# A change to a kernel

A Trainium2 kernel in raw Bass. Each change is traced through the code before it is run; then its result is given, and at the end why.

## The inputs

From the reference program:

~~~python
kernel_name = 'mk_adaln_d1_jaxref_r8_2c10f5'
~~~

The reference program's inputs, by name, type and shape:

~~~text
L0_attn_hidden_states: float32 [16, 256, 128]
L0_attn_Wq: float32 [256, 128]
L0_attn_Wk: float32 [256, 128]
L0_attn_Wv: float32 [128, 128]
L0_attn_Wo: float32 [128, 128]
L0_ffn_Ws: float32 [128, 8]
L0_ffn_bs: float32 [8]
L0_ffn_W1: float32 [8, 128, 512]
L0_ffn_b1: float32 [8, 512]
L0_ffn_W2: float32 [8, 512, 128]
L0_ffn_b2: float32 [8, 128]
L0_c: float32 [16, 128]
L0_wmod: float32 [128, 768]
~~~

## The kernel

This version passes the check below. Parts that the changes do not touch are left out, as marked.

~~~python
import concourse.bass as bass
from concourse import mybir
from contextlib import ExitStack
def adaln_block_kernel(
    nc: bass.Bass,
    x: bass.AP,
    wqk: bass.AP,
    wv: bass.AP,
    wo: bass.AP,
    ws: bass.AP,
    bs: bass.AP,
    w1: bass.AP,
# ... lines 13 to 18 left out
):
# ... lines 20 to 22 left out
    i32 = mybir.dt.int32
# ... lines 24 to 26 left out
    AX = mybir.AxisListType
    P = 128
    NTOK, D = x.shape
    NB = c.shape[0]
    SEQ = NTOK // NB
    NT = NTOK // P
# ... lines 33 to 35 left out
    UT = 4
    UTOK = UT * P
    UNITS = NT // UT
    BK = 64
    NE = ws.shape[1]
# ... lines 41 to 45 left out
    EPS_DEN = 2e-12
    ROW = 2 * D + NE
    NC = 8
    NXG = 5
    NOB = 3
# ... lines 51 to 56 stand in the diff
    W2 = 132
    rows = nc.dram_tensor("token_rows", (NTOK, ROW), fp32).ap()
    modrow = nc.dram_tensor("mod_rows", (4, NB * D), fp32).ap()
    ctx = ExitStack()
    with ctx:
        def sb(name, shape, dt):
            return ctx.enter_context(nc.sbuf_tensor(name, shape, dt))
        def sem(name):
            return ctx.enter_context(nc.semaphore(name))
        xall = sb("xall", [P, NT, D], fp32)
# ... lines 67 to 70 left out
        wqk_sb = sb("wqk_sb", [P, 4, P], fp32)
        wv_sb = sb("wv_sb", [P, 2, PAIRS * HD], fp32)
        wo_sb = sb("wo_sb", [P, D], fp32)
        ident = sb("ident", [P, P], fp32)
        ones_f = sb("ones_f", [P, P], fp32)
        mask = sb("mask", [P, 2, BK], fp32)
        half_neg = sb("half_neg", [P, UT], fp32)
# ... lines 78 to 82 left out
        stats1 = sb("stats1", [P, UT, 6], fp32)
        mom1 = [sb(f"mom1_{p}", [P, UT, 2], fp32) for p in range(2)]
        vare1 = sb("vare1", [P, UT], fp32)
        rstd1 = [sb(f"rstd1_{p}", [P, UT], fp32) for p in range(2)]
        xn1 = sb("xn1", [P, UT, D], fp32)
# ... lines 88 to 103 left out
        iota_i = area_f[:, taken[0]:taken[0] + CT + CAP].bitcast(i32)
        own2 = area_f[:, taken[0] + CT + CAP:taken[0] + CT + CAP + P].rearrange("p (h e c) -> p h e c", h=2, e=NE)
        area_b = area[:, :, :, :].rearrange("p a h t -> p (a h t)")
        p_all = area_f[:, 0:NTOK // 2]
        p_odd = area_f[:, NTOK // 2:NTOK // 2 + NACT]
        pr_rep = area_f[:, NTOK:NTOK + NTOK // 2].rearrange("p (t e c) -> p t e c", t=NT, e=NE)
        hits = area_b[:, 4 * NTOK - NTOK // 2:4 * NTOK]
        signs = area_b[:, 3 * NTOK:3 * NTOK + NACT]
# ... lines 112 to 125 left out
        head_i = sb("head_i", [P, 1], i32)
        head_odd = sb("head_odd", [P, 1], i32)
        head_m = sb("head_m", [P, 2], fp32)
        csum = sb("csum", [P, 4], fp32)
        xc1 = sb("xc1", [P, UT, D], fp32)
        row_i = sb("row_i", [P, 1], i32)
# ... lines 132 to 148 left out
        last_stats = sb("last_stats", [P, 2, 6], fp32)
        last_mom = sb("last_mom", [P, 2, 2], fp32)
        last_vare = sb("last_vare", [P, 2], fp32)
        last_rstd = sb("last_rstd", [P, 2], fp32)
# ... lines 153 to 158 stand in the diff
        sm = sb("sm", [P, NT], fp32)
        rsm = sb("rsm", [P, NT], fp32)
        pr = sb("pr", [P, NE, NT], fp32)
        pr_te = sb("pr_te", [P, NT, NE], fp32)
        cnt = sb("cnt", [P, 1], fp16)
        cnt_s = sb("cnt_s", [P, 1], fp16)
        reached = sb("reached", [P, NE * NC], fp32)
        steps_up = sb("steps_up", [P, 1], fp32)
        delta = sb("delta", [P, 1], i32)
        next_base = sb("next_base", [P, 2], i32)
        base = sb("base", [P, 2], i32)
        digits = sb("digits", [P, len(SHIFTS)], i32)
        part_i = sb("part_i", [P, 1], i32)
        fold = sb("fold", [P, NE * NC], fp16)
        fold_s = sb("fold_s", [P, NE * NC], fp16)
        own = sb("own", [P, NE * NC], fp32)
# ... lines 175 to 179 left out
        after = sb("after", [P, P], bf16)
        slot = sb("slot", [P, CT], fp32)
        slot_i = sb("slot_i", [P, CAP], mybir.dt.int16)
        pick = sb("pick", [P, 2, 4, 2 * NT + 1], bf16)
        pick_t = sb("pick_t", [P, 4, P], bf16)
        at_block = sb("at_block", [P, 1], i32)
        block_first = sb("block_first", [P, 1], fp32)
        n_tile = sb("n_tile", [P, 2, 2], bf16)
        first = sb("first", [P, 2, 2], fp32)
        begun = sb("begun", [P, 4, CAP], bf16)
        low = sb("low", [P, 2, CT, P], bf16)
        inside = sb("inside", [P, NE, CT], fp32)
        idx = sb("idx", [P, NE, CT], i32)
# ... lines 193 to 199 stand in the diff
        s_x1t = sem("second_unit_loaded")
        s_wa = sem("projection_weights_loaded")
        s_wb = sem("output_weights_loaded")
        s_wf = sem("ffn_weights_loaded")
# ... lines 204 to 251 left out
        s_mol = sem("last_moments_ready")
# ... lines 253 to 262 left out
        s_h2t = sem("h2_t_ready")
        s_lgp = sem("logits_psum")
        s_lg = sem("logits_ready")
        s_cb = sem("routing_consts_ready")
# ... lines 267 to 280 stand in the diff
        s_cnt = sem("counted")
        s_cns = sem("signs_summed")
        s_tot = sem("totals_psum")
        s_rch = sem("reached_counted")
# ... lines 285 to 314 left out
        NX = 3
# ... lines 316 to 332 left out
        def _(eng):
# ... lines 334 to 339 left out
            eng.dma_start(wqk_sb[:, :, :], wqk.rearrange("p (g m) -> p g m", g=4)).then_inc(s_wa, 16)
            eng.dma_start(wv_sb[:, :, :], wv.rearrange("p (a m) -> p a m", a=2)).then_inc(s_wa, 16)
            eng.dma_start(xall[:, UT:2 * UT, :], xv[:, UT:2 * UT, :]).then_inc(s_x1t, 16)
            eng.dma_start(wo_sb[:, :], wo).then_inc(s_wb, 16)
            eng.dma_start(ws_sb[:, :], ws).then_inc(s_wb, 16)
            eng.dma_start(bs_sb[:, :], bs.unsqueeze(0).broadcast_to([P, NE])).then_inc(s_wb, 16)
            eng.wait_ge(s_x, 16)
            for n in range(NX - 1):
                t0, t1 = (2 * UT + k * (NT - 2 * UT) // (NX - 1) for k in (n, n + 1))
                eng.dma_start(xall[:, t0:t1, :], xv[:, t0:t1, :]).then_inc(s_x, 16)
# ... lines 350 to 354 left out
            for n, t in enumerate((ga_sb, cb_sb, sb_sb)):
                eng.dma_start(t[:, :, :].rearrange("p b d -> p (b d)"),
                              modrow[n, :].unsqueeze(0).broadcast_to([P, NB * D])).then_inc(s_bc, 16)
# ... lines 358 to 371 left out
            def store_gate(v, bb):
                b = v * 2 + bb
                eng.dma_start(rows[bass.ds(b * SEQ, SEQ), D:2 * D],
                              modrow[3, bass.ds(b * D, D)].unsqueeze(0).broadcast_to([SEQ, D])).then_inc(s_gbrow, 16)
# ... lines 376 to 392 left out
        def _(eng):
# ... lines 394 to 396 left out
            nc.gpsimd.memset(ident[:, :], 0.0).then_inc(s_k0, 1)
# ... lines 398 to 412 left out
            eng.dma_start(b2_sb[:, :, :].rearrange("p e d -> p (e d)"),
                          b2.rearrange("e d -> (e d)").unsqueeze(0).broadcast_to([P, NE * D])).then_inc(s_bias, 16)
            def routing_constants():
# ... lines 416 to 446 left out
                nc.gpsimd.tensor_tensor(fold[:, :], ident[:, 0:P // 2], ident[:, P // 2:P], ALU.add).then_inc(s_ci, 1)
                eng.wait_ge(s_ci, 3)
                nc.gpsimd.tensor_scalar(fold_s[:, :], fold[:, :], -0.5, None, ALU.mult)
                nc.gpsimd.affine_select(out=before32[:, :], in_=blk32[:, :], compare_op=ALU.is_gt, fill=0.0, base=0,
                                        pattern=[[1, P]], channel_multiplier=-1).then_inc(s_cb, 1)
            def rstd(n, s_mo, s_ve, s_rs, mom, vare, rs):
# ... lines 453 to 455 left out
                nc.gpsimd.tensor_scalar(vare, mom[:, :, 1], EPS_LN, None, ALU.add).then_inc(s_ve, 1)
# ... lines 457 to 462 left out
            def residual_add(v, bb):
                eng.wait_ge(s_x1o[bb], 16 * v + 16)
                eng.wait_ge(s_ga, 2 * v + bb + 1)
                t0 = v * UT + 2 * bb
                nc.gpsimd.tensor_tensor(x1[bb][:, :, :], gated[:, :, :], xall[:, bass.ds(t0, 2), :], ALU.add)\
                    .then_inc(s_x1, 1)
            def modulate2(v, bb):
# ... lines 470 to 473 left out
                nc.gpsimd.tensor_tensor(h2c[:, :, :], xn2[:, :, :],
                                        cb_sb[:, bass.ds(b, 1), :].broadcast_to([P, 2, D]), ALU.mult).then_inc(s_h2c, 1)
                eng.wait_ge(s_h2c, n + 2)
                nc.gpsimd.tensor_tensor(h2[bb][:, :, :], h2c[:, :, :],
                                        sb_sb[:, bass.ds(b, 1), :].broadcast_to([P, 2, D]), ALU.add).then_inc(s_h2, 1)
            def normalise1(u, par):
                eng.wait_ge(s_rs1, u + 1)
                wait(eng, s_htp, u)
                per_token = lambda t: t.unsqueeze(2).broadcast_to([P, UT, D])
                nc.gpsimd.tensor_tensor(xc1[:, :, :], xall[:, bass.ds(u * UT, UT), :], per_token(mom1[par][:, :, 0]),
                                        ALU.subtract).then_inc(s_xc1, 1)
                eng.wait_ge(s_xc1, u)
                k = nc.gpsimd.tensor_tensor(xn1[:, :, :], xc1[:, :, :], per_token(rstd1[par][:, :]), ALU.mult)
# ... lines 487 to 489 left out
            def unit(u, par, first, last):
                v = u - 1
                if not last:
                    normalise1(u + 1, 1 - par)
                if first:
# ... lines 495 to 497 left out
                if not first:
# ... lines 499 to 501 left out
                    modulate2(v, 0)
                    rstd2_of(v, 1)
                    modulate2(v, 1)
                if not (isinstance(u, int) and u >= UNITS - 2):
# ... lines 506 to 512 stand in the diff
            eng.wait_ge(s_vel, 1)
            nc.gpsimd.tensor_tensor(last_rstd[:, :], last_vare[:, :], half_neg[:, 0:2], ALU.pow).then_inc(s_rsl, 1)
            def gather(e, j0=0, j1=CT):
                if j0 == 0 and e >= NXG:
# ... lines 517 to 523 left out
            def scatter(e):
                if e:
                    eng.wait_ge(s_sc, 16 * CT * e)
                for j in range(CT):
                    eng.wait_ge(s_o, CT * e + j + 1)
                    eng.indirect_dma_start(out=out[:, :],
                                           out_offset=bass.IndirectOffsetOnAxis(ap=idx[:, e, j:j + 1].bitcast(u32), axis=0),
                                           in_=o_sb[e % NOB][:, j, :], in_offset=None, compute_op=ALU.add)\
# ... lines 532 to 558 left out
        def _(eng):
            eng.dma_start(xall[:, 0:UT, :], x.rearrange("(t p) d -> p t d", p=P)[:, 0:UT, :]).then_inc(s_x, 16)
            eng.wait_ge(s_c, 16)
            nc.scalar.activation(c_exp[:, :], c_sb[:, :], ACT.Exp, scale=-1.0).then_inc(s_mod[0], 1)
            eng.wait_ge(s_const, 1)
            for p in range(2):
                k = nc.scalar.activation(v_bd[p][:, :, :, :].rearrange("p j r d -> p (j r d)")
                                         .rearrange("p (a b) -> p a b", b=P),
                                         ones_f[:, :].unsqueeze(1).broadcast_to([P, 16, P]), ACT.Copy, scale=0.0)
            k.then_inc(s_vz, 1)
            def q_copy(u, g, par):
                eng.wait_ge(s_qp, 2 * u + g + 1)
                nc.scalar.activation(q_sb[par][g], ps[:, B_FR if g else B_F2, :], ACT.Copy).then_inc(s_q, 1)
# ... lines 572 to 585 left out
            def v_copies(u, par):
                eng.wait_ge(s_vp, u + 1)
                for rows_of, at in ((slice(BK, P), HD + 1), (slice(0, BK), 0)):
                    k = nc.scalar.activation(v_bd[par][rows_of, :, :, at:at + HD].rearrange("p j r d -> p (j r) d"),
                                             ps[rows_of, B_F2, :].rearrange("p (a d) -> p a d", d=HD), ACT.Copy)
# ... lines 591 to 605 left out
            def h2_copy(v, bb, bank=B_PO):
                eng.wait_ge(s_h2p, 2 * v + bb + 1)
                nc.scalar.activation(h2_t[:, :], ps[:, bank, 0:SEQ], ACT.Copy).then_inc(s_h2t, 1)
# ... lines 609 to 613 left out
            def unit(u, par, first, last):
                v = u - 1
                square2(u, 0)
                if not first and not (isinstance(u, int) and u == 1):
# ... lines 618 to 623 left out
                if not last:
# ... lines 625 to 628 left out
                if not first:
                    h2_copy(v, 0)
                if not last:
                    q_copy(u + 1, 0, 1 - par)
                    k_copy(u + 1, 1 - par)
                square(u, 1, 1, 0)
                square(u, 1, 1, 1)
# ... lines 636 to 659 stand in the diff
                with nc.allow_low_precision(reason="whole numbers up to 2048 are exact in float16"):
# ... lines 661 to 667 stand in the diff
                eng.wait_ge(s_ptk, h + 1)
                nc.scalar.activation(pick_t[:, h:4:2, 0:P - 1],
                                     ps[:, PRE_BANK[h], 0:2 * P].rearrange("p (a q) -> p a q", a=2)[:, :, 0:P - 1],
                                     ACT.Copy).then_inc(s_pkt, 1)
# ... lines 672 to 678 left out
        def _(eng):
            eng.sem_inc(s_lg, 1)
            nc.vector.memset(begun[:, 0, :], 0.0).then_inc(s_fill, 1)
            eng.wait_ge(s_mod[0], 1)
            nc.vector.tensor_scalar(c_den[:, :], c_exp[:, :], 1.0, None, ALU.add).then_inc(s_mod[1], 1)
            eng.wait_ge(s_mod[1], 1)
            nc.vector.reciprocal(c_sig[:, :], c_den[:, :]).then_inc(s_mod[2], 1)
            eng.wait_ge(s_mod[2], 1)
            nc.vector.tensor_tensor(c_silu[:, :], c_sb[:, :], c_sig[:, :], ALU.mult).then_inc(s_mod[3], 1)
            def moments1(n, par):
                wait(eng, s_mo1, n)
                for t in range(UT):
                    k = nc.vector.bn_stats(stats1[:, t, :],
                                           xall[:, bass.ds(n * UT + t, 1), :].rearrange("p o d -> p (o d)"))
# ... lines 693 to 696 left out
                for t in range(UT):
                    k = nc.vector.bn_aggr(mom1[par][:, t, :], stats1[:, t, :])
                k.then_inc(s_mo1, 1)
            def k_copy(u, par):
# ... lines 701 to 703 left out
                for h in range(2):
                    k = nc.vector.tensor_scalar(k_bd[par][1][:, :, h, :], src, head_m[:, h:h + 1], None, ALU.mult)
                k.then_inc(s_k[1], 1)
            def mask_first(u, qd, bb):
                eng.wait_ge(s_sq, 6 * u + 3 * qd + bb + 2)
                w = wgt[bb]
                m2 = mask[:, :, :].rearrange("p a q -> p (a q)").unsqueeze(1).broadcast_to([P, 4, 2 * BK])
                m1 = mask[:, 0:1, :].broadcast_to([P, 4, BK])
                d = w[:, :, 1, 0:2 * BK]
                nc.vector.scalar_tensor_tensor(d, d, 1.0, m2, ALU.add, ALU.mult)
                d = w[:, :, 0, 0:BK]
                nc.vector.scalar_tensor_tensor(d, d, 1.0, m1, ALU.add, ALU.mult).then_inc(s_mk, 1)
            def mask_2(u, qd):
                eng.wait_ge(s_sq, 6 * u + 3 * qd + 1)
                d = wgt2[qd][:, :, :, 0:BK].rearrange("p c b q -> p (c b) q")
                nc.vector.scalar_tensor_tensor(d, d, 1.0, mask[:, 0:1, :].broadcast_to([P, 8, BK]), ALU.add, ALU.mult)\
                    .then_inc(s_mk, 1)
            def y_out(Q, bb, qd):
                eng.wait_ge(s_pv, Q + 1)
                nc.vector.tensor_scalar(csum[:, 1:4], ps[:, B_PV, SEQ:SEQ + 3], csum[:, 0:1], None, ALU.add).then_inc(s_cs, 1)
# ... lines 724 to 728 left out
            def y_norm(v, bb):
# ... lines 730 to 734 left out
                nc.vector.reciprocal(rec[:, :, :], y_s[:, :, HD:2 * HD + 2:HD + 1]).then_inc(s_rec, 1)
# ... lines 736 to 785 left out
            def logits(v, bb, bank=B_PO):
                swapped = isinstance(v, int) and v == UNITS - 1
                eng.wait_ge(s_lgp, 2 * v + (2 - bb if swapped else bb + 1))
                nc.vector.tensor_tensor(lg[:, :, bass.ds(v * UT + 2 * bb, 2)],
                                        ps[:, bank, SEQ:SEQ + 2 * NE].rearrange("p (t e) -> p e t", t=2),
                                        bs_sb[:, :].unsqueeze(2).broadcast_to([P, NE, 2]), ALU.add).then_inc(s_lg, 1)
# ... lines 792 to 801 left out
            nc.vector.tensor_scalar(head_m[:, 1:2], head_odd[:, :], 1.0 / FD, None, ALU.mult).then_inc(s_hm, 1)
            eng.wait_ge(s_hm, 2)
            nc.vector.tensor_scalar(head_m[:, 0:1], head_m[:, 1:2], -1.0, 1.0, ALU.mult, ALU.add).then_inc(s_hm, 1)
# ... lines 805 to 807 left out
            nc.vector.tensor_scalar(eps_at[:, 1:2], row_i[:, :], 2 * HD + 1, EPS_DEN, ALU.is_equal, ALU.mult).then_inc(s_hm, 1)
            eng.wait_ge(s_hm, 5)
            nc.vector.tensor_tensor(csum[:, 0:1], eps_at[:, 0:1], eps_at[:, 1:2], ALU.add).then_inc(s_hm, 1)
# ... lines 811 to 826 left out
            for h in range(2):
                k = nc.vector.tensor_scalar(k_bd[0][0][:, :, h, :], ps[:, B_FR, :].rearrange("p (b k) -> p b k", k=BK),
                                            head_m[:, h:h + 1], None, ALU.mult)
            k.then_inc(s_k[0], 1)
            def mod_rows():
                eng.wait_ge(s_mod[12], 1)
                nc.vector.tensor_copy(mod_sb[:, :, :].rearrange("b n d -> b (n d)")[:, 0:512], ps[0:NB, B_PO, :])
                nc.vector.tensor_copy(mod_sb[:, :, :].rearrange("b n d -> b (n d)")[:, 512:768], ps[0:NB, B_PV, 0:256])\
                    .then_inc(s_mod[7], 1)
            def gates():
                eng.wait_ge(s_mod[7], 1)
                g = mod_sb[:, 2:6:3, :]
                nc.vector.tensor_scalar(g_sign[:, :, :], g, 0.0, 2.0, ALU.is_ge, ALU.mult)
                nc.vector.scalar_tensor_tensor(g_mag[:, :, :], g, -1.0, g, ALU.mult, ALU.max).then_inc(s_mod[8], 1)
# ... lines 841 to 843 left out
                nc.vector.scalar_tensor_tensor(modout[:, 0:4:3, :], g_sign[:, :, :], 1.0, g_mag[:, :, :],
                                               ALU.subtract, ALU.mult)
                nc.vector.tensor_scalar(modout[:, 1, :], mod_sb[:, 4, :], 1.0, None, ALU.add)
                nc.vector.tensor_copy(modout[:, 2, :], mod_sb[:, 3, :]).then_inc(s_mod[9], 1)
            def unit(u, par, first, last):
# ... lines 849 to 851 left out
                if not first:
# ... lines 853 to 856 left out
                if not first and not (isinstance(u, int) and u == 1):
                    logits(v - 1, 1)
                if first:
                    mod_rows()
                mask_first(u, 0, 0)
                if first:
                    gates()
                if not first:
# ... lines 865 to 871 left out
                if not first:
# ... lines 873 to 875 left out
                if not first:
# ... lines 877 to 879 left out
                if not first:
                    normalise2(v, 1)
                y_out(4 * u + 1, 1, 0)
                if not first:
                    logits(v, 0)
                if not (isinstance(u, int) and u >= UNITS - 2):
# ... lines 886 to 891 stand in the diff
            y_out(4 * v + 2, 0, 1)
            logits(v - 1, 1)
            y_norm(v, 0)
            y_out(4 * v + 3, 1, 1)
# ... lines 896 to 901 stand in the diff
            for t in range(2):
                k = nc.vector.bn_stats(last_stats[:, t, :], x1[1][:, t, :])
            k.then_inc(s_stl, 1)
            eng.wait_ge(s_stl, 1)
            alone(eng)
# ... lines 907 to 912 stand in the diff
            nc.vector.tensor_tensor(h2c[:, :, :], xn2[:, :, :], cb_sb[:, 2 * v:2 * v + 1, :].broadcast_to([P, 2, D]), ALU.mult)\
                .then_inc(s_h2c, 1)
            eng.wait_ge(s_rsl, 1)
            for t in range(2):
                k = nc.vector.tensor_scalar(last_xn2[:, t, :], x1[1][:, t, :], last_mom[:, t, 0:1], last_rstd[:, t:t + 1],
                                            ALU.subtract, ALU.mult)
# ... lines 919 to 921 left out
            nc.vector.tensor_tensor(h2[0][:, :, :], h2c[:, :, :], sb_sb[:, 2 * v:2 * v + 1, :].broadcast_to([P, 2, D]), ALU.add)\
                .then_inc(s_h2, 1)
            eng.wait_ge(s_cb, 2)
            for n, shift in enumerate(SHIFTS):
                k = nc.vector.tensor_scalar(digits[:, n:n + 1], part_i[:, :], NC - 1, shift, ALU.bitwise_and,
# ... lines 927 to 930 left out
            nc.vector.tensor_scalar(block_first[:, :], at_block[:, :], 0.0, -float(NT), ALU.is_equal, ALU.mult)\
                .then_inc(s_bf, 1)
            eng.wait_ge(s_bf, 2)
            nc.vector.tensor_scalar(pick_t[:, 2:4, P - 1:P], block_first[:, :].unsqueeze(1).broadcast_to([P, 2, 1]), 1.0, None,
                                    ALU.add).then_inc(s_bf, 1)
            logits(v, 1, T_BANK)
            logits(v, 0)
            done = [0]
            def link(ins):
                done[0] += 1
# ... lines 941 to 966 stand in the diff
                    eng.wait_ge(s_pex, 2)
                eng.wait_ge(s_bs, n + 2)
                c0 = 0 if last else NACT
                with nc.allow_low_precision(reason="whole numbers up to 2048 are exact in float16"):
                    nc.vector.tensor_scalar(hits[:, c0:], p_all[:, c0:], base[:, 1:2].bitcast(fp32), 0.0, ALU.is_ge, ALU.add,
                                            accum_out=cnt[:, :]).then_inc(s_cnt, 1)
                summed = shift >= 9
                if summed:
                    nc.vector.tensor_scalar(next_base[:, 0:1], base[:, 0:1], -2.0 ** shift, None, ALU.add)
                    nc.vector.scalar_tensor_tensor(next_base[:, 1:2], base[:, 0:1], -2.0 ** shift,
                                                   digits[:, n + 1:n + 2], ALU.add, ALU.add).then_inc(s_nb, 1)
                elif not last:
                    nc.vector.tensor_copy(next_base[:, 0:1], base[:, 0:1])
                    nc.vector.tensor_tensor(next_base[:, 1:2], base[:, 0:1], digits[:, n + 1:n + 2], ALU.bitwise_or)
                eng.wait_ge(s_tot, n + 1)
                nc.vector.scalar_tensor_tensor(reached[:, :], ps[:, 4, 0:NE * NC], float(CAP if last else CAP - NACT),
                                               own[:, :], ALU.is_ge, ALU.mult, accum_out=steps_up[:, :])                    .then_inc(s_rch, 1)
                eng.wait_ge(s_rch, n + 1)
                if summed:
                    eng.wait_ge(s_nb, n + 1)
                    nc.vector.scalar_tensor_tensor(base[:, :], steps_up[:, :].broadcast_to([P, 2]), 2.0 ** shift,
                                                   next_base[:, :], ALU.mult, ALU.add).then_inc(s_bs, 1)
                    continue
                nc.vector.tensor_scalar(delta[:, :], steps_up[:, :], -1.0, 2.0 ** shift, ALU.add, ALU.mult)\
                    .then_inc(s_dl, 1)
                eng.wait_ge(s_dl, n - sum(t >= 9 for t in SHIFTS) + 1)
                if last:
                    nc.vector.tensor_tensor(base[:, 0:1], base[:, 0:1], delta[:, :], ALU.bitwise_or).then_inc(s_bs, 1)
                else:
                    nc.vector.tensor_tensor(base[:, :], next_base[:, :], delta[:, :].broadcast_to([P, 2]),
                                            ALU.bitwise_or).then_inc(s_bs, 1)
            eng.wait_ge(s_bs, len(SHIFTS) + 2)
            nc.vector.tensor_scalar(thr_sel[:, :], sel[:, :], base[:, 0:1].bitcast(fp32), None, ALU.mult)\
                .then_inc(s_ts, 1)
            eng.wait_ge(s_thp, 1)
            for h in range(2):
                thr_b = ps[:, 4, 64 + 4 * h:68 + 4 * h].unsqueeze(2).broadcast_to([P, 4, NT])
                nc.vector.tensor_tensor(pick[:, h, :, 1:NT + 1], pr[:, 4 * h:4 * h + 4, :], thr_b, ALU.is_gt)
                nc.vector.tensor_tensor(pick[:, h, :, NT + 1:2 * NT + 1], pr[:, 4 * h:4 * h + 4, :], thr_b, ALU.is_equal)\
                    .then_inc(s_pick, 1)
            for h in range(2):
                eng.wait_ge(s_fp, h + 1)
                nc.vector.tensor_copy(first[:, h, :], ps[:, FIRST_BANK[h], 0:2]).then_inc(s_first, 1)
                eng.wait_ge(s_first, h + 1)
                for a in range(2):
                    k = nc.vector.tensor_scalar(begun[:, 2 * a + h, :], slot_i[:, :], first[:, h, a:a + 1], None, ALU.is_ge)
                k.then_inc(s_beg, 1)
            def count_inside(e, j0=0, j1=CT):
# ... lines 1015 to 1019 left out
                for j in range(j0, j1):
                    k = nc.vector.tensor_scalar(low[:, e % 2, j, 0:P - 1], ps[:, bank, j * P:(j + 1) * P - 1],
                                                slot[:, j:j + 1], -float(P), ALU.is_le, ALU.add,
# ... lines 1023 to 1030 left out
            nc.vector.scalar_tensor_tensor(idx[:, 0, 0:1], ps[:, SLOT_BANK[4], P - 1:P], float(P), inside[:, 0, 0:1],
                                           ALU.mult, ALU.add).then_inc(s_idx0, 1)
            count_inside(0, 1, CT)
            for e in range(NE):
# ... lines 1035 to 1038 left out
                nc.vector.scalar_tensor_tensor(idx[:, e, j0:], ps[:, SLOT_BANK[e], (j0 + 1) * P - 1:512:P], float(P),
                                               inside[:, e, j0:], ALU.mult, ALU.add).then_inc(s_idx, 1)
# ... lines 1041 to 1045 left out
            for n, (e, j0, j1) in enumerate(PIECES):
# ... lines 1047 to 1051 left out
                for j in range(j0, j1):
# ... lines 1053 to 1059 left out
                    nc.vector.scalar_tensor_tensor(o_sb[e % NOB][:, j, :], o_b[:, j, :],
                                                   g[:, j, 2 * D + e:2 * D + e + 1], g[:, j, D:2 * D],
                                                   ALU.mult, ALU.mult).then_inc(s_o, 1)
# ... lines 1063 to 1065 left out
        def _(eng):
            mm = nc.tensor.matmul
            tr = nc.tensor.transpose
# ... lines 1069 to 1095 left out
            def score(par, qd, bb, key, cc, col):
                t0 = bb * SEQ
                r = slice(2 * FD * cc, 2 * FD * cc + 2 * FD)
                return mm(ps[:, cc, col:col + SEQ - key * BK],
                          k_bd[par][qd][r, 4 * bb + key, :, :].rearrange("p a k -> p (a k)"),
                          q_sb[par][qd][r, t0 + key * BK:t0 + SEQ], start=True, stop=True)
# ... lines 1102 to 1115 left out
            def weighted(u, par, qd, bb):
# ... lines 1117 to 1121 left out
                for j in range(4):
                    for cc in range(4):
                        k = mm(ps[32 * cc:32 * cc + 32, B_PV, j * BK:SEQ + (3 if j < 3 else 0)],
# ... lines 1125 to 1127 left out
            def project_out(v, bb, bank=B_PO):
                eng.wait_ge(s_yd, 2 * v + bb + 1)
                if bb == 0:
                    eng.wait_ge(s_lg, 2 * v + 1)
                elif bank == B_PO:
                    eng.wait_ge(s_ga, 2 * v + 1)
                for t in range(2):
                    k = mm(ps[:, bank, SEQ + t * P:SEQ + (t + 1) * P], y_d[bb][:, t * P:(t + 1) * P], wo_sb[:, :],
                           start=True, stop=True)
                k.then_inc(s_at, 1)
            def to_h2_t(v, bb, last=False):
                if last and bb:
# ... lines 1140 to 1142 left out
                eng.wait_ge(s_ga, 2 * v + (1 if last and bb == 0 else 2))
                if bb and not last:
                    eng.wait_ge(s_lg, 2 * v + 2)
                bank = T_BANK if last and bb else B_PO
                for t in range(2):
                    k = tr(ps[:, bank, t * P:(t + 1) * P], h2[bb][:, t, :], ident[:, :])
                k.then_inc(s_h2pl if last and bb else s_h2p, 1)
            def route(v, bb, bank=B_PO):
                if bank == T_BANK:
# ... lines 1152 to 1154 left out
                h_now = last_h2_t if bank == T_BANK else h2_t
                for t in range(2):
                    k = mm(ps[:, bank, SEQ + t * NE:SEQ + (t + 1) * NE], h_now[:, t * P:(t + 1) * P], ws_sb[:, :],
                           start=True, stop=True)
# ... lines 1159 to 1165 stand in the diff
            eng.wait_ge(s_fill, 1)
            keep_busy(8)
            eng.wait_ge(s_const, 1)
            eng.wait_ge(s_mod[3], 1)
            tr(ps[:, 0, 0:NB], c_silu[:, :], ident[0:NB, 0:NB]).then_inc(s_mod[4], 1)
            eng.wait_ge(s_mod[5], 1)
            eng.wait_ge(s_mod[10], 16)
            mm(ps[:, 0, NB:2 * NB], wmod_sb[:, D:2 * D], c_t[:, :], start=True, stop=True)
            mm(ps[:, 0, 2 * NB:3 * NB], wmod_sb[:, 0:D], c_t[:, :], start=True, stop=True).then_inc(s_mod[6], 1)
# ... lines 1175 to 1182 left out
            def unit(u, par, first, last):
                v = u - 1
                later = not first and not (isinstance(u, int) and u == 1)
# ... lines 1186 to 1188 left out
                if first:
                    mm(ps[0:NB, B_PO, :], c_t[:, :], wmod_sb[:, 0:512], start=True, stop=True)
                    mm(ps[0:NB, B_PV, 0:256], c_t[:, :], wmod_sb[:, 512:768], start=True, stop=True).then_inc(s_mod[12], 1)
# ... lines 1192 to 1198 left out
                if not first:
# ... lines 1200 to 1202 left out
                if first:
                    eng.wait_ge(s_mod[7], 1)
                weighted(u, par, 0, 0)
                if not last:
                    to_h_t(u + 1)
                if not first:
                    project_out(v, 1)
                scores_2(u, par, 1)
                if not last:
# ... lines 1212 to 1214 left out
                if not first:
                    to_h2_t(v, 0)
                if not last:
                    project_k(u + 1, 0)
                scores(u, par, 1, 1)
                if not first:
                    route(v, 0)
                if not last:
# ... lines 1223 to 1232 left out
            keep_warm(3)
            eng.wait_ge(s_ys, 2 * v + 2)
            keep_warm(1)
            eng.wait_ge(s_rec, 2 * v + 2)
            keep_warm(2)
            project_out(v, 1, T_BANK)
            keep_warm(2)
# ... lines 1240 to 1250 stand in the diff
            to_h2_t(v, 0, True)
# ... lines 1252 to 1278 stand in the diff
                if not last:
                    eng.wait_ge(s_cns, n + 1)
# ... lines 1281 to 1286 stand in the diff
            for h in range(2):
                eng.wait_ge(s_pick, h + 1)
                for a in range(2):
                    for q in range(4):
                        k = mm(ps[32 * q:32 * q + 32, NUM_BANK[h], a:a + 1], pick[:, h, q, 1 + 32 * a:33 + 32 * a],
                               upto[:, P - 1:P], start=True, stop=True)
                k.then_inc(s_ntp, 1)
                for a in range(2):
                    for q in range(4):
                        at = ps[32 * q:32 * q + 32, PRE_BANK[h], a * P:(a + 1) * P]
                        mm(at, pick[:, h, q, 1 + 32 * a:33 + 32 * a], upto[:, :], start=True, stop=False)
                        k = mm(at, pick[:, h, q, 32 * a:32 + 32 * a], after[:, :], start=False, stop=True)
# ... lines 1299 to 1301 left out
                mm(ps[:, at, 0:2], before32[:, :], n_tile[:, h, :], start=True, stop=False, skip_group_check=True)
                mm(ps[:, at, 1:2], blk32[:, :], n_tile[:, h, 0:1], start=False, stop=True, skip_group_check=True)\
                    .then_inc(s_fp, 1)
            for h in range(2):
# ... lines 1306 to 1309 left out
                for j in range(CT):
                    for a in range(2):
                        for q in range(4):
                            g = 2 * a + h
                            bank = SLOT_BANK[4 if h == j == q == 0 else 4 * h + q]
                            k = mm(ps[:, bank, j * P:(j + 1) * P],
# ... lines 1316 to 1321 left out
            def to_x_t(n):
# ... lines 1323 to 1331 left out
                for j in range(j0, j1):
                    k = tr(ps[:, 6 + n % 2, j * P:(j + 1) * P], xg[e % NXG][:, j, 0:D], ident[:, :])
                k.then_inc(s_xtp, 1)
            to_x_t(0)
            for n, (e, j0, j1) in enumerate(PIECES):
                eng.wait_ge(s_xt, n + 1)
                for k in range(FC):
# ... lines 1339 to 1342 left out
                    mm(ps[:, k, j0 * P:j1 * P], w1_sb[:, e, k * P:(k + 1) * P], x_t[n % 2][:, j0 * P:j1 * P],
# ... lines 1344 to 1349 left out
                for j in range(j0, j1):
                    if CT * e + j >= 2:
                        eng.wait_ge(s_ob, CT * e + j - 1)
                    for k in range(FC):
                        last = mm(ps[:, 4 + j % 2, j * P:(j + 1) * P], g_sb[:, k, j * P:(j + 1) * P], w2_sb[:, e, k, :],
                                  start=(k == 0), stop=(k == FC - 1))
                    last.then_inc(s_op, 1)
# ... lines 1357 to 1388 left out
~~~

## The check

Each version is built for the chip and then run in the instruction-level simulator with its race detector on. The run must end, and the outputs must be finite and agree with the reference within bounds. A version can fail by a data race, a semaphore race, a deadlock, NaN or inf, wrong values, a read of memory that it has not written, or a refusal by the build. The simulator fills memory that was never written with NaN and refuses most reads of bytes that still belong to an earlier tile.

## Change 1, to the kernel above

~~~diff
--- before.py
+++ after.py
@@ -51,6 +51,8 @@
     PIECES = [(e, 0, CT) for e in range(NE - 1)] + [(NE - 1, 0, 2), (NE - 1, 2, CT)]
     LATE = NXG + 1
     NACT = 1024
+    NA = NT - 2 * UT
+    NODD = NACT // 64
     SHIFTS = [27, 24, 21, 18, 15, 12, 9, 6, 3, 0]
     COL0, COL3, COL1 = 0, 256, 320
     WH = 260
@@ -153,6 +155,9 @@
         last_xn2 = sb("last_xn2", [P, 2, D], fp32)
         last_h2_t = sb("last_h2_t", [P, SEQ], fp32)
         lg = sb("lg", [P, NE, NT], fp32)
+        pair4 = sb("pair4", [P, 4, NA], fp32)
+        pair2 = sb("pair2", [P, 2, NA], fp32)
+        pr_odd = sb("pr_odd", [P, NE, NODD], fp32)
         mx = sb("mx", [P, NT], fp32)
         sh = sb("sh", [P, NE, NT], fp32)
         ex = sb("ex", [P, NE, NT], fp32)
@@ -193,7 +198,7 @@
         o_sb = [sb(f"o_sb{n}", [P, CT, D], fp32) for n in range(NOB)]
         ps = ctx.enter_context(nc.psum_tensor("ps", [P, 8, 512], fp32))
         B_F2, B_PV, B_FR, B_PO = 4, 5, 6, 7
-        T_BANK = 0
+        T_BANK = 6
         SLOT_BANK = [6, 0, 1, 2, 3, 7, 4, 5]
         PRE_BANK, NUM_BANK, FIRST_BANK = [2, 5], [0, 7], [1, 4]
         s_x = sem("x_loaded")
@@ -267,14 +272,27 @@
         s_ci = sem("iota_ready")
         s_bias = sem("ffn_biases_loaded")
         s_blk = sem("quadrant_blocks_ready")
+        s_mxa = sem("early_maximum_step")
+        s_sha = sem("early_logits_shifted")
+        s_exa = sem("early_exp_ready")
+        s_sma = sem("early_sum_step")
+        s_rsa = sem("early_reciprocal")
+        s_pra = sem("early_probs_ready")
+        s_odd = sem("odd_probs_ready")
+        s_repa = sem("early_probs_repeated")
+        s_repo = sem("odd_probs_repeated")
+        s_repl = sem("last_probs_repeated")
+        s_rep2 = sem("first_half_repeated")
+        s_ptpa = sem("early_probs_by_candidate_psum")
+        s_ptpo = sem("odd_probs_by_candidate_psum")
+        s_ptpl = sem("last_probs_by_candidate_psum")
+        s_ptp2 = sem("first_half_by_candidate_psum")
         s_r = sem("routing_vector_step")
         s_sh = sem("logits_shifted")
         s_ex = sem("exp_ready")
         s_pr = sem("probs_ready")
         s_pte = sem("probs_by_token")
         s_pro = sem("probs_stored")
-        s_ptp = sem("probs_by_candidate_psum")
-        s_rep = [sem(f"probs_repeated_{n}") for n in ("first", "second")]
         s_podd = sem("probs_odd_ready")
         s_pall = sem("probs_second_half_ready")
         s_pex = sem("probs_first_half_ready")
@@ -506,7 +524,19 @@
                     rstd1_of(u + 2, par)
             units(eng, unit)
             v = UNITS - 1
+            eng.wait_ge(s_mxa, 1)
+            nc.gpsimd.tensor_tensor(sh[:, :, 0:NA], lg[:, :, 0:NA], mx[:, 0:NA].unsqueeze(1).broadcast_to([P, NE, NA]),
+                                    ALU.subtract).then_inc(s_sha, 1)
+            eng.wait_ge(s_exa, 1)
+            nc.gpsimd.tensor_tensor(pair4[:, :, :], ex[:, 0:4, 0:NA], ex[:, 4:8, 0:NA], ALU.add).then_inc(s_sma, 1)
+            eng.wait_ge(s_sma, 1)
+            nc.gpsimd.tensor_tensor(pair2[:, :, :], pair4[:, 0:2, :], pair4[:, 2:4, :], ALU.add).then_inc(s_sma, 1)
+            eng.wait_ge(s_sma, 2)
+            nc.gpsimd.tensor_tensor(sm[:, 0:NA], pair2[:, 0, :], pair2[:, 1, :], ALU.add).then_inc(s_sma, 1)
             residual_add(v, 0)
+            eng.wait_ge(s_rsa, 1)
+            nc.gpsimd.tensor_tensor(pr[:, :, 0:NA], ex[:, :, 0:NA], rsm[:, 0:NA].unsqueeze(1).broadcast_to([P, NE, NA]),
+                                    ALU.mult).then_inc(s_pra, 1)
             rstd2_of(v, 0)
             eng.wait_ge(s_mol, 1)
             nc.gpsimd.tensor_scalar(last_vare[:, :], last_mom[:, :, 1], EPS_LN, None, ALU.add).then_inc(s_vel, 1)
@@ -636,24 +666,37 @@
                 if not last:
                     v_copies(u + 1, 1 - par)
             units(eng, unit)
+            eng.wait_ge(s_sha, 1)
+            nc.scalar.activation(ex[:, :, 0:NA], sh[:, :, 0:NA], ACT.Exp).then_inc(s_exa, 1)
             h2_copy(UNITS - 2, 1)
+            def repeat(t0, t1, of):
+                return nc.scalar.activation(pr_rep[:, t0:t1, :, :],
+                                            of[:, :, t0:t1].rearrange("p e t -> p t e").unsqueeze(3)
+                                            .broadcast_to([P, t1 - t0, NE, NC]), ACT.Copy)
+            eng.wait_ge(s_pra, 1)
+            repeat(NODD, NA, pr).then_inc(s_repa, 1)
+            eng.wait_ge(s_ptpa, 1)
+            nc.scalar.activation(p_all[:, NACT:NACT + 512], ps[:, 2, :], ACT.Copy).then_inc(s_pall, 1)
+            eng.wait_ge(s_odd, 1)
+            for n in range(2):
+                repeat(NODD // 2 * n, NODD // 2 * (n + 1), pr_odd).then_inc(s_repo, 1)
+            nc.scalar.activation(pr_te[:, 0:NA, :].rearrange("p t e -> p e t"), pr[:, :, 0:NA], ACT.Copy)
             eng.wait_ge(s_h2pl, 1)
             nc.scalar.activation(last_h2_t[:, :], ps[:, T_BANK, 0:SEQ], ACT.Copy).then_inc(s_h2tl, 1)
             h2_copy(UNITS - 1, 0)
+            for n in range(2):
+                eng.wait_ge(s_ptpo, n + 1)
+                nc.scalar.activation(p_odd[:, 512 * n:512 * n + 512], ps[:, n, :], ACT.Copy).then_inc(s_podd, 1)
             eng.wait_ge(s_cb, 2)
             eng.wait_ge(s_sh, 1)
-            nc.scalar.activation(ex[:, :, :], sh[:, :, :], ACT.Exp).then_inc(s_ex, 1)
+            nc.scalar.activation(ex[:, :, NA:NT], sh[:, :, NA:NT], ACT.Exp).then_inc(s_ex, 1)
             eng.wait_ge(s_pr, 1)
-            nc.scalar.activation(pr_rep[:, NT // 2:NT, :, :],
-                                 pr[:, :, NT // 2:NT].rearrange("p e t -> p t e").unsqueeze(3)
-                                 .broadcast_to([P, NT // 2, NE, NC]), ACT.Copy).then_inc(s_rep[1], 1)
-            nc.scalar.activation(pr_te[:, :, :].rearrange("p t e -> p e t"), pr[:, :, :], ACT.Copy).then_inc(s_pte, 1)
+            nc.scalar.activation(pr_te[:, NA:NT, :].rearrange("p t e -> p e t"), pr[:, :, NA:NT], ACT.Copy).then_inc(s_pte, 1)
             eng.wait_ge(s_pte, 1)
             with nc.allow_non_contiguous_dma(reason="eight probabilities a token"):
                 eng.dma_start(rows[:, 2 * D:ROW].rearrange("(t p) e -> p t e", p=P), pr_te[:, :, :]).then_inc(s_pro, 16)
-            for n in range(2, 4):
-                eng.wait_ge(s_ptp, n + 1)
-                nc.scalar.activation(p_all[:, 512 * n:512 * n + 512], ps[:, n, :], ACT.Copy).then_inc(s_pall, 1)
+            eng.wait_ge(s_ptpl, 1)
+            nc.scalar.activation(p_all[:, NACT + 768:NACT + 1024], ps[:, 3, 256:512], ACT.Copy).then_inc(s_pall, 1)
             for n in range(len(SHIFTS) - 1):
                 eng.wait_ge(s_podd, 2)
                 eng.wait_ge(s_bs, n + 2)
@@ -661,7 +704,10 @@
                     nc.scalar.activation(signs, p_odd, ACT.Sign, scale=-1.0, bias=base[:, 1:2].bitcast(fp32),
                                          accum_out=cnt_s[:, :]).then_inc(s_cns, 1)
                 if n < 2:
-                    nc.scalar.activation(p_all[:, 512 * n:512 * n + 512], ps[:, n, :], ACT.Copy).then_inc(s_pex, 1)
+                    repeat(NODD // 2 * n, NODD // 2 * (n + 1), pr).then_inc(s_rep2, 1)
+                elif n < 4:
+                    eng.wait_ge(s_ptp2, n - 1)
+                    nc.scalar.activation(p_all[:, 512 * n - 1024:512 * n - 512], ps[:, n - 2, :], ACT.Copy).then_inc(s_pex, 1)
             for h in range(2):
                 eng.wait_ge(s_ntp, h + 1)
                 nc.scalar.activation(n_tile[:, h, :], ps[:, NUM_BANK[h], 0:2], ACT.Copy).then_inc(s_nt, 1)
@@ -886,6 +932,10 @@
                     if first:
                         eng.wait_ge(s_x, 16 * NX)
                     moments1(u + 2, par)
+                if last:
+                    eng.wait_ge(s_lg, 2 * v + 1)
+                    nc.vector.tensor_reduce(mx[:, 0:NA], lg[:, :, 0:NA].rearrange("p e t -> p t e"), AX.X, ALU.max)\
+                        .then_inc(s_mxa, 1)
                 mask_first(u, 1, 1)
             units(eng, unit)
             v = UNITS - 1
@@ -896,6 +946,8 @@
             gate(v, 0)
             y_norm(v, 1)
             moments2(v, 0)
+            eng.wait_ge(s_sma, 3)
+            nc.vector.reciprocal(rsm[:, 0:NA], sm[:, 0:NA]).then_inc(s_rsa, 1)
             gate(v, 1, T_BANK)
             last_residual(v)
             eng.wait_ge(s_x1l, 1)
@@ -907,6 +959,9 @@
             for t in range(2):
                 k = nc.vector.bn_aggr(last_mom[:, t, :], last_stats[:, t, :])
             k.then_inc(s_mol, 1)
+            eng.wait_ge(s_pra, 1)
+            nc.vector.tensor_scalar(pr_odd[:, :, :].bitcast(i32), pr[:, :, 0:NODD].bitcast(i32), 1, None, ALU.bitwise_or)\
+                .then_inc(s_odd, 1)
             normalise2(v, 0)
             eng.wait_ge(s_h2o[0], 16 * v + 16)
             eng.wait_ge(s_xn2, 2 * v + 1)
@@ -941,26 +996,26 @@
                 ins.then_inc(s_r, 1)
                 eng.wait_ge(s_r, done[0])
             eng.wait_ge(s_lg, 2 * UNITS + 1)
-            link(nc.vector.tensor_reduce(mx[:, :], lg[:, :, :].rearrange("p e t -> p t e"), AX.X, ALU.max))
-            nc.vector.tensor_tensor(sh[:, :, :], lg[:, :, :], mx[:, :].unsqueeze(1).broadcast_to([P, NE, NT]),
+            link(nc.vector.tensor_reduce(mx[:, NA:NT], lg[:, :, NA:NT].rearrange("p e t -> p t e"), AX.X, ALU.max))
+            nc.vector.tensor_tensor(sh[:, :, NA:NT], lg[:, :, NA:NT], mx[:, NA:NT].unsqueeze(1).broadcast_to([P, NE, NT - NA]),
                                     ALU.subtract).then_inc(s_sh, 1)
-            eng.wait_ge(s_ex, 1)
-            link(nc.vector.tensor_reduce(sm[:, :], ex[:, :, :].rearrange("p e t -> p t e"), AX.X, ALU.add))
-            link(nc.vector.reciprocal(rsm[:, :], sm[:, :]))
-            nc.vector.tensor_tensor(pr[:, :, :], ex[:, :, :], rsm[:, :].unsqueeze(1).broadcast_to([P, NE, NT]),
-                                    ALU.mult).then_inc(s_pr, 1)
             eng.wait_ge(s_bs, 1)
             nc.vector.memset(base[:, 0:1], 0)
             nc.vector.tensor_copy(base[:, 1:2], digits[:, 0:1]).then_inc(s_bs, 1)
+            eng.wait_ge(s_ex, 1)
+            link(nc.vector.tensor_reduce(sm[:, NA:NT], ex[:, :, NA:NT].rearrange("p e t -> p t e"), AX.X, ALU.add))
+            link(nc.vector.reciprocal(rsm[:, NA:NT], sm[:, NA:NT]))
+            nc.vector.tensor_tensor(pr[:, :, NA:NT], ex[:, :, NA:NT], rsm[:, NA:NT].unsqueeze(1).broadcast_to([P, NE, NT - NA]),
+                                    ALU.mult).then_inc(s_pr, 1)
             eng.wait_ge(s_pr, 1)
-            nc.vector.tensor_copy(pr_rep[:, 0:NT // 2, :, :],
-                                  pr[:, :, 0:NT // 2].rearrange("p e t -> p t e").unsqueeze(3)
-                                  .broadcast_to([P, NT // 2, NE, NC])).then_inc(s_rep[0], 1)
             for n in range(2):
-                eng.wait_ge(s_ptp, n + 1)
-                nc.vector.tensor_scalar(p_odd[:, 512 * n:512 * n + 512].bitcast(i32), ps[:, n, :].bitcast(i32), 1, None,
-                                        ALU.bitwise_or).then_inc(s_podd, 1)
-            eng.wait_ge(s_pall, 2)
+                t0 = NA + n * UT
+                nc.vector.tensor_copy(pr_rep[:, t0:t0 + UT, :, :],
+                                      pr[:, :, t0:t0 + UT].rearrange("p e t -> p t e").unsqueeze(3)
+                                      .broadcast_to([P, UT, NE, NC])).then_inc(s_repl, 1)
+            eng.wait_ge(s_ptpl, 1)
+            nc.vector.tensor_copy(p_all[:, NACT + 512:NACT + 768], ps[:, 3, 0:256]).then_inc(s_pall, 1)
+            eng.wait_ge(s_pall, 3)
             for n, shift in enumerate(SHIFTS):
                 last = n == len(SHIFTS) - 1
                 if last:
@@ -1159,7 +1214,10 @@
                 k.then_inc(s_lgp, 1)
             def keep_warm(n):
                 for i in range(n):
-                    mm(ps[:, 1, 0:P], wqk_sb[:, 0, :], wqk_sb[:, 1, :], start=True, stop=True)
+                    mm(ps[:, B_PV, 0:P], wqk_sb[:, 0, :], wqk_sb[:, 1, :], start=True, stop=True)
+            def by_candidate(i):
+                return tr(ps[:, i // 4, i % 4 * P:(i % 4 + 1) * P],
+                          pr_rep[:, 2 * i:2 * i + 2, :, :].rearrange("p t e c -> p (t e c)"), ident[:, :])
             def keep_busy(n):
                 for i in range(n):
                     mm(ps[:, B_PV, :], begun[:, 0, 0:P], begun[:, 0, :], start=True, stop=True)
@@ -1240,11 +1298,20 @@
             eng.wait_ge(s_ga, 2 * v + 2)
             keep_warm(1)
             eng.wait_ge(s_x1l, 1)
+            keep_warm(2)
+            eng.wait_ge(s_repa, 1)
+            for i in range(8, 12):
+                k = by_candidate(i)
+            k.then_inc(s_ptpa, 1)
+            eng.wait_ge(s_mol, 1)
             keep_warm(3)
-            eng.wait_ge(s_mol, 1)
-            keep_warm(4)
             eng.wait_ge(s_rsl, 1)
-            keep_warm(2)
+            for i in range(8):
+                if i % 4 == 0:
+                    eng.wait_ge(s_repo, i // 4 + 1)
+                k = by_candidate(i)
+                if i % 4 == 3:
+                    k.then_inc(s_ptpo, 1)
             eng.wait_ge(s_xnl, 1)
             keep_warm(3)
             to_h2_t(v, 1, True)
@@ -1252,27 +1319,22 @@
             route(v, 1, T_BANK)
             route(v, 0)
             eng.wait_ge(s_lg, 2 * UNITS + 1)
-            keep_warm(2)
+            keep_warm(1)
             eng.wait_ge(s_r, 1)
             keep_warm(1)
             eng.wait_ge(s_sh, 1)
-            keep_warm(4)
+            keep_warm(3)
             eng.wait_ge(s_ex, 1)
-            keep_warm(2)
+            keep_warm(1)
             eng.wait_ge(s_r, 2)
             keep_warm(1)
             eng.wait_ge(s_r, 3)
             keep_warm(1)
-            eng.wait_ge(s_pr, 1)
-            keep_warm(2)
-            eng.wait_ge(s_pr, 1)
-            for i in range(NT // 2):
-                if i % 8 == 0:
-                    eng.wait_ge(s_rep[i // 8], 1)
-                k = tr(ps[:, i // 4, i % 4 * P:(i % 4 + 1) * P],
-                       pr_rep[:, 2 * i:2 * i + 2, :, :].rearrange("p t e c -> p (t e c)"), ident[:, :])
-                if i % 4 == 3:
-                    k.then_inc(s_ptp, 1)
+            for i in range(12, 16):
+                if i % 2 == 0:
+                    eng.wait_ge(s_repl, i // 2 - 5)
+                k = by_candidate(i)
+            k.then_inc(s_ptpl, 1)
             eng.wait_ge(s_cb, 2)
             for n in range(len(SHIFTS)):
                 last = n == len(SHIFTS) - 1
@@ -1281,6 +1343,11 @@
                     mm(ps[:, 4, 0:NE * NC], cnt_s[:, 0:1].broadcast_to([P, P]), fold_s[:, :], start=True, stop=False)
                 eng.wait_ge(s_cnt, n + 1)
                 mm(ps[:, 4, 0:NE * NC], cnt[:, 0:1].broadcast_to([P, P]), fold[:, :], start=last, stop=True)                    .then_inc(s_tot, 1)
+                if n < 2:
+                    eng.wait_ge(s_rep2, n + 1)
+                    for i in range(4 * n, 4 * n + 4):
+                        k = by_candidate(i)
+                    k.then_inc(s_ptp2, 1)
             eng.wait_ge(s_ts, 1)
             mm(ps[:, 4, 64:64 + NE], ones_f[:, :], thr_sel[:, :], start=True, stop=True).then_inc(s_thp, 1)
             eng.wait_ge(s_bf, 3)
~~~

### Trace

**Step 1. Inventory, in diff order.**
- Constants: NA = NT - 2*UT and NODD = NACT // 64 = 16. The old loop of NT//2 transposes filled banks 0 to 3 four at a time, so NT = 32, NA = 24, UNITS = 8.
- SBUF: `pair4`, `pair2`, `pr_odd` (384 + 192 + 512 = 1088 bytes per partition).
- `T_BANK` goes 0 -> 6.
- Semaphores: fifteen new; `s_ptp` and `s_rep` removed.
- GpSimd: early shift, sum tree and probability product on tiles 0 to 23.
- ScalarE: early exp, `repeat`, copies of banks 2, 0, 1, half of bank 3, then banks 0 and 1 again.
- VectorE: early max, early reciprocal, `pr_odd`, tail softmax on tiles 24 to 31, two repeats, the other half of bank 3.
- TensorE: `keep_warm` moves to B_PV; `by_candidate` groups 8-11, 0-7 (odd), 12-15, 0-7 (plain).

**Step 2. Is `lg[:, :, 0:24]` complete at the early max?** `eng.sem_inc(s_lg, 1)` gives 1. Each `logits` adds one. The wait in unit 7 has v = 6, so it needs 13 = 1 + 12, that is units 0 to 5, tiles 0 to 23. `logits(v - 1, 1)` in that unit makes 13 and `logits(v, 0)` makes 14, touching tiles 24 and 25 only. The range is right.

**Step 3. Does the early chain close into a cycle?**
- VectorE raises `s_mxa` in unit 7; GpSimd raises `s_sha`; ScalarE raises `s_exa`; GpSimd raises `s_sma` to 3, waiting at 1 and 2 between its adds.
- VectorE's `moments2(v, 0)` needs `residual_add(v, 0)`, which follows the adds on GpSimd and does not wait for `s_rsa`.
- VectorE then raises `s_rsa`, and GpSimd raises `s_pra`.
- VectorE waits for `s_pra` only after `s_mol`, and GpSimd produces `s_pra` before it asks for `s_mol`.
- ScalarE does `h2_copy(UNITS - 2, 1)` before waiting for `s_pra`, so `logits(6, 1)` is not starved.
No cycle is found.

**Step 4. Early candidates.** `repeat(16, 24, pr)` raises `s_repa`; TensorE transposes i = 8..11, tiles 16 to 23, into `ps[:, 2, :]`. ScalarE copies this to `p_all[:, 1024:1536]` after `s_ptpa`. Odd pieces: `repeat(0, 8)` and `repeat(8, 16)` from `pr_odd`; i = 0 waits for 1, i = 4 waits for 2; banks 0 and 1. ScalarE reads each after `s_ptpo` 1 and 2. `pr_odd` is written under `s_pra` and read under `s_odd`. The writers precede the readers.

**Step 5. Reuse of `pr_rep` and banks 0 and 1.** The plain repeats overwrite tiles 0 to 15 in rounds n = 0 and 1. The odd transposes had read them before `s_ptpo`, for which ScalarE waited. TensorE rewrites bank 0 after `s_rep2` >= 1, and ScalarE issued and awaited its bank reads earlier: round n = 0 waits for `s_podd` 2, its own completions of both copies. Rounds 2 and 3 wait for `s_ptp2` 1 and 2 and fill `p_all[:, 0:512]` and `[512:1024]`. The last VectorE round waits for `s_pex` 2. This ordering holds.

**Step 6. `T_BANK` = 6.** This is B_FR. For unit 7 its q and k data were copied out before that unit's scores could use them, and `project_out(v, 1, T_BANK)` comes after `weighted`. Later slots reuse bank 6 far downstream. Closed on the printed consumers.

**Step 7. `keep_warm` on B_PV.** The first tail call is `keep_warm(3)` before `eng.wait_ge(s_ys, 2 * v + 2)`. It writes `ps[:, 5, 0:128]`, where the last `weighted` result lies for `y_out(4 * v + 3, 1, 1)`. Is that read complete? The lines just before (1223 to 1232) are left out, as is the rest of `y_out`. A wait there may close it. It stays open and is not counted as established. The later calls follow `s_ys` and `s_rec`, which appear downstream of that read.

**Step 8. Last group, bank 3.** VectorE repeats tiles 24-27 and 28-31, raising `s_repl` to 1 and 2. TensorE: i = 12 waits for 12 // 2 - 5 = 1, i = 14 waits for 2. All four write `ps[:, 3, :]`, then one `s_ptpl` increment. Two engines consume it:
- ScalarE: `eng.wait_ge(s_ptpl, 1)` then `p_all[:, NACT + 768:NACT + 1024], ps[:, 3, 256:512]`.
- VectorE: `eng.wait_ge(s_ptpl, 1)` then `p_all[:, NACT + 512:NACT + 768], ps[:, 3, 0:256]`.
Destinations are 1792..2047 and 1536..1791, disjoint. The source columns are disjoint too, but both are bank 3 on all 128 partitions.

**Step 9. Does anything order those two reads?** ScalarE's preceding wait is `s_pte`, its own copy, which follows `s_pr`. VectorE's preceding work is the two repeats. Both are released by the same increment, and neither waits for the other's `s_pall`; the only `s_pall` wait, for 3, comes after both. TensorE has to wait for `s_repl` and run four transposes, while ScalarE only has a small 64-element copy and a DMA issue, so both engines are probably parked at `s_ptpl` when it rises. The Trainium skill's PSUM page says that ScalarE and VectorE on one bank and quadrant at once raise PSUM_COLLISION, reads against reads and disjoint columns included. The removed code avoided this: ScalarE read banks 2 and 3 while VectorE read 0 and 1, and ScalarE touched 0 only after `s_podd` 2. This is a fault by the chip's rule.

**Step 10. Remaining places.** `s_pall` totals 1 (bank 2) + 1 + 1 = 3, matching its wait. `s_r` links are now max, sum, reciprocal: TensorE's waits for 1, 2, 3 are met. `pr_te[:, 0:24]` and `[24:32]` are written before `s_pte`; ScalarE is a strict FIFO queue. The second write waits on `s_pr`, well after the first; the increment sits on the later one. `base` is initialised between `s_sh` and `s_ex`, after `s_bs` 1, and round 0 still waits for 2. GpSimd operands are all SBUF fp32.

**Step 11. Weighing.** Routing values, counts and the wait graph trace clean. Two places concern PSUM: the B_PV warm-up write, undecided because of unseen lines, and the paired bank 3 reads, unordered on printed lines. The second needs the checker to treat two readers in one bank as a conflict, which is the main uncertainty. The forecast is an unordered PSUM bank access, in B_PV if no hidden wait protects it, otherwise in bank 3.

Verdict before the run: it fails with a data race (chance of passing: 39 in 100).

### Result

The version failed with a data race.

~~~text
PsumBankConflict: PSUM bank conflict (core 0): Activation READ(ps) and the earlier DVE READ(ps) both use PSUM bank 3, partitions 0-31, and nothing orders them: the earlier instruction is DVE instruction #480 and engine Activation is only synchronized with DVE instructions through #479.
Prior Instruction I-2365 : DVE TensorCopy wait:S[last_probs_by_candidate_psum]>=1 out=[dt.float32@area_set+1536:[[16384, 128], [1, 256]]] in=[dt.float32@ps_set+1536:[[4096, 128], [1, 256]]]  update:S[probs_second_half_ready]++1
Current Instruction I-1347 : ACT Activation wait:S[last_probs_by_candidate_psum]>=1 out=[dt.float32@area_set+1792:[[16384, 128], [1, 256]]] in=[dt.float32@ps_set+1792:[[4096, 128], [1, 256]], 0, 1, 0] func=ActivationFunctionType.Copy  update:S[probs_second_half_ready]++1
~~~

## Trying a fix

Step 9 found this fault. Prior I-2365 is VectorE's `ps[:, 3, 0:256]` read (ps offset 1536, instruction #480); current I-1347 is ScalarE's `256:512` read (offset 1792). Both wait only for `s_ptpl`, so ScalarE knows VectorE through #479 and must await its copy.

~~~diff
--- before.py
+++ after.py
@@ -697,4 +697,5 @@
                 eng.dma_start(rows[:, 2 * D:ROW].rearrange("(t p) e -> p t e", p=P), pr_te[:, :, :]).then_inc(s_pro, 16)
             eng.wait_ge(s_ptpl, 1)
+            eng.wait_ge(s_pall, 2)
             nc.scalar.activation(p_all[:, NACT + 768:NACT + 1024], ps[:, 3, 256:512], ACT.Copy).then_inc(s_pall, 1)
             for n in range(len(SHIFTS) - 1):
~~~

Before ScalarE's last copy, `s_pall` can reach 2 only through its bank 2 copy and VectorE's bank 3 copy, so the reads become ordered. The third increment follows the new wait, and VectorE's wait for 3 stays reachable. VectorE's copy needs nothing that ScalarE issues after that wait, so no cycle arises. The remaining risk is a later fault in the counting rounds or left-out consumers; the printed reuse of banks 0 and 1 looks ordered. Chance of passing: 87 in 100.

The patched version passed the check.

The run confirms that ScalarE's wait for `s_pall` 2 orders the two reads and closes no cycle; a chip run was not made. It cures the fault; the two bank 3 copies can no longer overlap. "must await its copy" is too strong: VectorE could wait for ScalarE instead, or one engine could copy all of `ps[:, 3, :]` with the final count adjusted.

## Why change 1 failed

The deciding rule is in the Trainium skill's PSUM page: two engines on one bank and 32-partition quadrant conflict, even as reads of disjoint columns. Before the change, VectorE read banks 0 and 1 and ScalarE banks 2 and 3, and ScalarE entered bank 0 only after `s_podd` 2. A chip would be harmed too where the two reads overlap in time: that page measured ScalarE-read with VectorE-read raising `PSUM_COLLISION`, mostly with wrong data.

The trace in hindsight. The forecast was right. Steps 8 and 9 decided it, and they hold. Step 11 left one doubt about them, whether the checker objects to two readers; the message settles that it does. Step 7's doubt, `keep_warm(3)` writing `B_PV` before the last `y_out` has read it, rested on left-out lines. The patched version keeps that write and passed, so the simulator met no conflict there; the deciding wait is still not printed. Step 3's need of `moments2(v, 0)` for `residual_add(v, 0)`, and step 6's early copying of the q and k data, also leaned on unprinted lines.

To carry over. When a change lets two engines reach one PSUM bank, for instance by splitting its evacuation between ScalarE and VectorE, check that something orders the two accesses or that they use different banks or quadrants; disjoint columns and a shared producer semaphore do not separate them.
